# A change to a kernel

A Trainium2 kernel in Tile for eight cores. Each change is traced through the code before it is run; then its result is given, and at the end why.

## The kernel

This version passes the check below.

~~~python
import numpy as np
import ml_dtypes
import concourse.bass as bass
from concourse import mybir
from contextlib import ExitStack
F32 = mybir.dt.float32
BF = mybir.dt.bfloat16
FH = mybir.dt.float16
ALU = mybir.AluOpType
ACT = mybir.ActivationFunctionType
AX = mybir.AxisListType
NS = 4
HN = 392
MAGIC = 1536.0
ALPHA = 37.0 / 64.0
BETA = 56.0
SUM_LO, SUM_HI = 1e-30, 1e34
def input_shard_spec():
    return {"x": (("core_a", "core_b", "hbm"), None, None, None)}
def _dct_const():
    n = 28
    v = np.arange(n)[:, None].astype(np.float64)
    j = np.arange(n)[None, :].astype(np.float64)
    f = np.cos(np.pi * (0.5 + j) * v / n) / np.sqrt(n) * np.where(v != 0, np.sqrt(2.0), 1.0)
    m = np.einsum("kh,vw->hwkv", f, f).reshape(784, 784)
    return np.ascontiguousarray(m.reshape(8, 98, 784).transpose(1, 0, 2)).astype(np.float16)
def _pack():
    p = np.arange(128)
    g = (p % 64) // 2
    parts = [("gm", (g[:, None] == g[None, :]) * 0.25, False)]
    dgm = np.zeros((128, 64))
    dgm[p, p % 64] = np.where(p < 64, 1.0, -1.0)
    parts.append(("dgm", dgm, False))
    lo = (p % 32 < 16).astype(np.float64)
    cols = np.stack([np.where(p < 64, 1.0, -1.0), lo * 2 - 1, -ALPHA * (1 - lo), (p % 32 == 16) * 1.0, lo], 1)
    parts.append(("cols", cols, False))
    parts.append(("ident", np.eye(128), True))
    pm = np.zeros((128, 4, 128))
    for hf in range(2):
        for c in range(64):
            for t in range(2):
                pm[64 * hf + c, 2 * hf + t, 32 * (c // 16) + 16 * t + c % 16] = 1.0
    parts.append(("perm", pm.reshape(128, 512), True))
    parts.append(("id64", np.abs(dgm), True))
    vm = np.zeros((128, 4, 17))
    for h in range(4):
        vm[32 * h : 32 * h + 16, h] = 1.0
    parts.append(("vmask", vm.reshape(128, 68), True))
    off, where, blocks = 0, {}, []
    for name, a, is_bf in parts:
        if is_bf:
            w = np.ascontiguousarray(a.astype(ml_dtypes.bfloat16)).view(np.float32)
        else:
            w = a.astype(np.float32)
        where[name] = (off, w.shape[1], is_bf)
        blocks.append(w)
        off += w.shape[1]
    return np.ascontiguousarray(np.concatenate(blocks, 1)), where
def kernel(tc, ins, outs):
    nc = tc.nc
    out = outs[0]
    ins = {k: v[tuple(slice(None) for _ in v.shape)] for k, v in ins.items()}
    x = ins["x"]
    V, S, G, PE = nc.vector, nc.scalar, nc.gpsimd, nc.tensor
    pack_np, where = _pack()
    d_pack = nc.inline_tensor(pack_np, name="c_pack")
    d_dct = nc.inline_tensor(_dct_const(), name="c_dct")
    with ExitStack() as es:
        cp = es.enter_context(tc.tile_pool(name="cp", bufs=1))
        wp = es.enter_context(tc.tile_pool(name="wp", bufs=2))
        pp = es.enter_context(tc.tile_pool(name="pp", bufs=4))
        psS = es.enter_context(tc.tile_pool(name="psS", bufs=2, space=bass.MemoryType.PSUM))
        psP = es.enter_context(tc.tile_pool(name="psP", bufs=3, space=bass.MemoryType.PSUM))
        psO = es.enter_context(tc.tile_pool(name="psO", bufs=1, space=bass.MemoryType.PSUM))
        def ct(name, shape, dt=F32):
            return cp.tile(shape, dt, name=name)
        def pst(shape, dt=F32):
            return psP.tile(shape, dt, tag="pre", name="pre")
        xH = ct("xH", [128, NS, HN], BF)
        xD = ct("xD", [128, NS, 784], BF)
        xv = x.rearrange("s c h w -> c s (h w)")
        def ld_h(eng, a, b):
            if b == a + 1:
                eng.dma_start(out=xH[:, a], in_=xv[:, a].rearrange("c (f n) -> f c n", f=2))
            else:
                for f in range(2):
                    eng.dma_start(out=xH[64 * f : 64 * f + 64, a:b], in_=xv[:, a:b, f * HN : f * HN + HN])
        def ld_d(eng, a, b):
            if b == a + 1:
                eng.dma_start(out=xD[:, a], in_=xv[:, a].unsqueeze(0).to_broadcast([2, 64, 784]))
            else:
                for f in range(2):
                    eng.dma_start(out=xD[64 * f : 64 * f + 64, a:b], in_=xv[:, a:b])
        pack = ct("pack", [128, pack_np.shape[1]])
        w0n = ct("w0n", [128, 2, 576], BF)
        fc1n = ct("fc1n", [16, 2, 64], BF)
        fc2n = ct("fc2n", [128, 2, 16], BF)
        fc2T = ct("fc2T", [17, 2, 2, 128], BF)
        w1n = ct("w1n", [128, 576], BF)
        wn = ct("wn", [96, 2, 2, 64], BF)
        won = ct("won", [64, 2, 64], BF)
        rows = ct("rows", [1, 404], BF)
        dct = ct("dct", [98, 8, 784], FH)
        ld_h(nc.sync, 0, 1)
        nc.scalar.dma_start(out=pack[:], in_=d_pack[:, :])
        ld_d(nc.sync, 0, 1)
        nc.gpsimd.dma_start(out=fc1n[:], in_=ins["L0_conv_fc1_w"].unsqueeze(1).to_broadcast([16, 2, 64]))
        nc.gpsimd.dma_start(out=fc2n[:], in_=ins["L0_conv_fc2_w"].rearrange("(k p) j -> p k j", p=128))
        b2 = ins["L0_conv_fc2_b"].rearrange("(one k p) -> one k p", one=1, k=2)
        nc.gpsimd.dma_start(out=fc2T[16:17, :, 0, :], in_=b2)
        nc.sync.dma_start(out=w0n[:], in_=ins["L0_conv_weight"].rearrange("(kp k2) o i a b -> (k2 o) kp (i a b)", k2=2))
        nc.gpsimd.dma_start(out=fc2T[16:17, :, 1, 0:64], in_=b2[:, :, 64:128])
        nc.gpsimd.dma_start(out=fc2T[16:17, :, 1, 64:128], in_=b2[:, :, 0:64])
        nc.scalar.dma_start(out=w1n[:], in_=ins["L1_conv_weight"].rearrange("o i a b -> o (i a b)").unsqueeze(0).to_broadcast([2, 64, 576]))
        RO = {"b": (0, 192), "gw": (192, 64), "gb": (256, 64), "bo": (320, 64), "sw": (384, 4), "sp": (388, 4), "sn": (392, 4)}
        for nm, key in (("sw", "L1_conv_w_scale"), ("sp", "L1_conv_ps_scale_p"), ("sn", "L1_conv_ps_scale_n"), ("b", "L3_conv_b_proj"), ("gw", "L3_conv_gn_w"), ("gb", "L3_conv_gn_b"), ("bo", "L3_conv_b_out")):
            o, n = RO[nm]
            nc.gpsimd.dma_start(out=rows[:, o : o + n], in_=ins[key].unsqueeze(0))
        ld_h(nc.sync, 1, 2)
        ld_d(nc.sync, 1, 2)
        for b in range(2):
            nc.sync.dma_start(out=wn[:, b], in_=ins["L3_conv_w_proj"][96 * b : 96 * b + 96].unsqueeze(1).to_broadcast([96, 2, 64]))
        nc.sync.dma_start(out=won[:], in_=ins["L3_conv_w_out"].unsqueeze(1).to_broadcast([64, 2, 64]))
        nc.sync.dma_start(out=dct[:], in_=d_dct[:, :, :])
        ld_h(nc.sync, 2, 4)
        ld_d(nc.sync, 2, 4)
        def cview(name):
            o, n, is_bf = where[name]
            v = pack[:, o : o + n]
            return v.bitcast(BF) if is_bf else v
        gm, dgm, cols, ident, id64 = (cview(n) for n in ("gm", "dgm", "cols", "ident", "id64"))
        perm = cview("perm").rearrange("p (k m) -> p k m", k=4)
        vmask = cview("vmask").rearrange("p (h d) -> p h d", h=4)
        sgn, sabs, kaug, vaug = (cols[:, i : i + 1] for i in range(4))
        X0 = [ct(f"X0_{s}", [128, 30, 32], FH) for s in range(2)]
        X1 = [ct(f"X1_{s}", [128, 30, 32], FH) for s in range(2)]
        AG = [ct(f"AG_{s}", [128, 6, 64], FH) for s in range(2)]
        HB = [ct(f"HB_{s}", [17, 1], FH) for s in range(NS)]
        VT = [ct(f"VT_{s}", [128, 32], FH) for s in range(2)]
        kR = [ct(f"kR_{s}", [128, 128], FH) for s in range(NS)]
        PBR = [ct(f"PBR_{s}", [128, 896], BF) for s in range(2)]
        epsv = ct("epsv", [1, 2])
        one1 = ct("one1", [1, 128])
        oneb = ct("oneb", [1, 128], BF)
        mhalf = ct("mhalf", [128, 1])
        magic_c = ct("magic_c", [128, 1])
        nbeta = ct("nbeta", [128, 1])
        G.memset(mhalf[:], -0.5)
        V.memset(epsv[:, 0:1], 0.0)
        V.memset(epsv[:, 1:2], 1e-5)
        V.memset(one1[:], 1.0)
        V.memset(oneb[:], 1.0)
        V.memset(magic_c[:], MAGIC)
        V.memset(nbeta[:], -BETA)
        for s in range(NS):
            V.memset(HB[s][:], 1.0)
        for i in range(2):
            for b in (X0[i], X1[i]):
                V.memset(b[:, :, 0:2], 0.0)
                V.memset(b[:, :, 30:32], 0.0)
            V.memset(X0[i][:, 0:1], 0.0)
            V.memset(X0[i][:, 28:30], 0.0)
            V.memset(X1[i][:, 29:30], 0.0)
            V.memset(AG[i][64:128, 3:6], 0.0)
            V.memset(VT[i][:], 0.0)
            G.memset(PBR[i][:, 784:896], 1.0)
        for s in range(NS):
            V.memset(kR[s][:], 0.0)
        fc1T = ct("fc1T", [128, 16], FH)
        W1 = ct("W1", [128, 6, 128], BF)
        sw32 = ct("sw32", [128, 12])
        sp32 = ct("sp32", [128, 4])
        sc1 = ct("sc1", [128, 4])
        DG = ct("DG", [128, 4, 64], BF)
        corr = ct("corr", [128, 1])
        WQ = ct("WQ", [128, 3, 4, 32], BF)
        brow = ct("brow", [1, 3, 4, 32], BF)
        bq = ct("bq", [128, 3])
        bq4 = ct("bq4", [128, 1])
        bvb = ct("bvb", [128, 4, 17], FH)
        WoT = ct("WoT", [128, 2, 64], BF)
        OT = [ct(f"OT_{s}", [128, 4, 128], BF) for s in range(2)]
        gwb = ct("gwb", [128, 4])
        def prep0():
            p = pst([128, 16], BF)
            PE.transpose(p[:], fc1n[:].rearrange("j d c -> j (d c)"), ident[0:16, 0:16])
            V.tensor_scalar(fc1T[:], p[:], 0.5, None, ALU.mult)
            p = pst([16, 2, 128], BF)
            for k in range(2):
                PE.transpose(p[:, k], fc2n[:, k], ident[:])
            V.tensor_copy(fc2T[0:16, :, 0, :], p[:])
            V.tensor_copy(fc2T[0:16, :, 1, 0:64], p[:, :, 64:128])
            V.tensor_copy(fc2T[0:16, :, 1, 64:128], p[:, :, 0:64])
        def prep1():
            p = pst([128, 12])
            PE.matmul(p[:], oneb[:], rows[:, 384:396], start=True, stop=True)
            V.tensor_copy(sw32[:], p[:])
            V.tensor_copy(sp32[0:64], sw32[0:64, 4:8])
            V.tensor_copy(sp32[64:128], sw32[64:128, 8:12])
            thr = ct("thr", [128, 3, 4])
            for i in range(3):
                V.tensor_scalar(thr[:, i], sw32[:, 0:4], 0.5 + i, None, ALU.mult)
            w1s = ct("w1s", [128, 4, 144], BF)
            V.tensor_scalar(w1s[:].rearrange("p g f -> p (g f)"), w1n[:], sgn, None, ALU.mult)
            wc = ct("wc", [128, 3, 4, 144], BF)
            for g in range(4):
                for i in range(3):
                    V.tensor_scalar(wc[:, i, g], w1s[:, g], thr[:, i, g : g + 1], None, ALU.is_ge if i == 1 else ALU.is_gt)
            yield
            V.tensor_tensor(wc[:, 0], wc[:, 0], wc[:, 1], ALU.add)
            wr = ct("wr", [128, 4, 144], BF)
            V.tensor_tensor(wr[:], wc[:, 0], wc[:, 2], ALU.add)
            w1q = ct("w1q", [128, 6, 4, 2, 16], BF)
            G.memset(w1q[:, 3:6, :, 1], 0.0)
            wr5 = wr[:].rearrange("p g (c a b) -> p b g c a", a=3, b=3)
            for t in range(3):
                for b in range(3):
                    V.tensor_copy(w1q[:, (0 if t < 2 else 3) + b, :, t % 2], wr5[:, b, :, :, t])
            yield
            for half in range(2):
                p = pst([128, 3, 128], BF)
                for i in range(3):
                    PE.transpose(p[:, i], w1q[:, 3 * half + i].rearrange("p g t c -> p (g t c)"), ident[:])
                S.copy(W1[:, 3 * half : 3 * half + 3], p[:])
            V.reciprocal(sc1[:], sp32[:])
            V.tensor_tensor(sc1[:], sw32[:, 0:4], sc1[:], ALU.mult)
            for g in range(4):
                V.tensor_scalar(DG[:, g], dgm, sp32[:, g : g + 1], None, ALU.mult)
            spd = ct("spd", [128, 4])
            V.tensor_tensor(spd[:], sw32[:, 8:12], sw32[:, 4:8], ALU.subtract)
            V.tensor_reduce(corr[:], spd[:], AX.X, ALU.add)
            V.tensor_scalar(corr[:], corr[:], MAGIC, None, ALU.mult)
        def prep3():
            p = pst([128, 2, 96], BF)
            for b in range(2):
                PE.transpose(p[:, b], wn[:, b].rearrange("r d c -> r (d c)"), ident[0:96, 0:96])
            V.memset(WQ[:, 1:3, :, 16:32], 0.0)
            pv = p[:].rearrange("p b (hh m d) -> p (b hh) m d", hh=2, m=3)
            V.tensor_copy(WQ[:, :, :, 0:16], pv.rearrange("p h m d -> p m h d"))
            V.tensor_copy(WQ[:, 0, :, 16:32], pv[:, :, 0])
            V.memset(brow[:], 0.0)
            rb = rows[:, 0:192].rearrange("o (h m d) -> o m h d", h=4, m=3)
            V.tensor_copy(brow[:, :, :, 0:16], rb)
            V.tensor_copy(brow[:, 0, :, 16:32], rb[:, 0])
            yield
            pb = pst([128, 6 + 68])
            for m in range(3):
                PE.matmul(pb[:, m : m + 1], brow[:, m].rearrange("o h d -> o (h d)"), oneb[:, 0:1], start=m == 0, stop=False, skip_group_check=True)
            for i, nm in enumerate(("gw", "gb", "bo")):
                o, n = RO[nm]
                PE.matmul(pb[:, 3 + i : 4 + i], dup[:, i], oneb[:, 0:1], start=False, stop=False, skip_group_check=True)
            PE.matmul(pb[:, 6:74], oneb[:], brow[:, 2, :, 0:17].rearrange("o h d -> o h d"), start=False, stop=True, skip_group_check=True)
            V.tensor_copy(bq[:], pb[:, 0:3])
            V.tensor_tensor(bq[:, 1:2], bq[:, 1:2], kaug, ALU.add)
            V.tensor_tensor(bq[:, 2:3], bq[:, 2:3], vaug, ALU.add)
            V.tensor_scalar(bq4[:], bq[:, 0:1], 4.0, None, ALU.mult)
            V.tensor_copy(gwb[:, 0:3], pb[:, 3:6])
            V.tensor_scalar(gwb[:, 3:4], pb[:, 5:6], 0.5, None, ALU.mult)
            V.memset(bvb[:], 1.0)
            V.tensor_copy(bvb[:, :, 0:16], pb[:, 6:74].rearrange("p (h d) -> p h d", d=17)[:, :, 0:16])
            p = pst([128, 64], BF)
            PE.transpose(p[:], won[:].rearrange("o d c -> o (d c)"), ident[0:64, 0:64])
            V.memset(WoT[:], 0.0)
            for k in range(2):
                V.tensor_copy(WoT[64 * k : 64 * k + 64, k], p[64 * k : 64 * k + 64])
                V.memset(OT[k][64:128, 3], 0.0)
        dup = ct("dup", [1, 3, 128], BF)
        def prep_dup():
            V.tensor_copy(dup[:].rearrange("o k (d c) -> o k d c", d=2), rows[:, 192:384].rearrange("o (k c) -> o k c", k=3).unsqueeze(2).to_broadcast([1, 3, 2, 64]))
        def stats(xin):
            st = wp.tile([128, 6], F32, name="st", bufs=4)
            V.bn_stats(st[:], xin)
            mv = wp.tile([128, 2], F32, name="mv", bufs=4)
            V.bn_aggr(mv[:], st[:])
            V.scalar_tensor_tensor(mv[:, 1:2], mv[:, 0:1], mv[:, 0:1], mv[:, 1:2], ALU.mult, ALU.add)
            yield
            pg = pst([128, 2])
            PE.matmul(pg[:], one1[:], epsv[:], start=True, stop=False)
            PE.matmul(pg[:], gm, mv[:], start=False, stop=True)
            g2 = wp.tile([128, 2], F32, name="g2", bufs=4)
            V.tensor_copy(g2[:], pg[:])
            var = wp.tile([128, 1], F32, name="var", bufs=4)
            V.scalar_tensor_tensor(var[:], g2[:, 0:1], g2[:, 0:1], g2[:, 1:2], ALU.mult, ALU.subtract, reverse1=True)
            r = wp.tile([128, 1], F32, name="r", bufs=4)
            G.tensor_tensor(r[:], var[:], mhalf[:], ALU.pow)
            nm = wp.tile([128, 1], F32, name="nm", bufs=4)
            V.scalar_tensor_tensor(nm[:], g2[:, 0:1], -1.0, r[:], ALU.mult, ALU.mult)
            yield
            return r, nm, mv
        x1 = [ct(f"x1_{s}", [128, HN]) for s in range(NS)]
        x2 = [ct(f"x2_{s}", [128, HN]) for s in range(NS)]
        x3 = [ct(f"x3_{s}", [128, HN]) for s in range(NS)]
        y3 = [ct(f"y3_{s}", [128, HN]) for s in range(NS)]
        oH = ct("oH", [128, NS, HN], BF)
        okc = ct("okc", [128, NS])
        def stage0(s):
            X = X0[s % 2]
            r, nm, mv = yield from stats(xH[:, s])
            pl = wp.tile([128, 1], FH, name="pl")
            V.tensor_scalar(pl[:], mv[:, 0:1], r[:, 0:1], nm[:, 0:1], ALU.mult, ALU.add)
            ph = pst([16, 1])
            PE.matmul(ph[:], fc1T[:], pl[:], start=True, stop=True)
            V.tensor_scalar(HB[s][0:16], ph[:], 0.0, None, ALU.max)
            py = pst([128, 4])
            for kp in range(2):
                for o in range(2):
                    i = 2 * kp + o
                    PE.matmul(py[:, i : i + 1], fc2T[:, kp, o], HB[s][:], start=i == 0, stop=i == 3, skip_group_check=True)
            mx = wp.tile([128, 1], F32, name="mx")
            V.tensor_reduce(mx[:], py[:], AX.X, ALU.max)
            ey = wp.tile([128, 4], F32, name="ey")
            V.tensor_scalar(ey[:], py[:], mx[:, 0:1], None, ALU.subtract)
            S.activation(ey[:], ey[:], ACT.Exp, scale=0.25)
            xd = xD[:, s].rearrange("p (h w) -> p h w", w=28)
            V.tensor_scalar(X[0:64, 1:29, 2:30], xd[0:64], r[0:64, 0:1], nm[0:64, 0:1], ALU.mult, ALU.add)
            V.tensor_scalar(X[64:128, 0:28, 2:30], xd[64:128], r[64:128, 0:1], nm[64:128, 0:1], ALU.mult, ALU.add)
            yield
            sm = wp.tile([128, 1], F32, name="sm")
            V.tensor_reduce(sm[:], ey[:], AX.X, ALU.add)
            V.reciprocal(sm[:], sm[:])
            dg = wp.tile([128, 2, 64], FH, name="dg")
            for kp in range(2):
                V.tensor_scalar(dg[:, kp], id64, ey[:, 2 * kp : 2 * kp + 1], sm[:, 0:1], ALU.mult, ALU.mult)
            pa = pst([128, 6, 64])
            w0v = w0n[:].rearrange("p kp (i a) -> p kp i a", a=9)
            for t in range(2):
                for dx in range(3):
                    for kp in range(2):
                        PE.matmul(pa[64 * t : 64 * t + 64, dx], w0v[:, kp, :, 3 * t + dx], dg[:, kp], start=dx == 0 and kp == 0, stop=t == 1 and dx == 2 and kp == 1, skip_group_check=True)
            for dx in range(3):
                for kp in range(2):
                    PE.matmul(pa[0:64, 3 + dx], w0v[:, kp, :, 6 + dx], dg[:, kp], start=False, stop=dx == 2 and kp == 1, skip_group_check=True)
            ag = AG[s % 2]
            V.tensor_copy(ag[:, 0:3], pa[:, 0:3])
            (S.copy if s == 0 else V.tensor_copy)(ag[0:64, 3:6], pa[0:64, 3:6])
            yield
            pc = pst([128, HN])
            for sl in range(6):
                for hf in range(2):
                    r0 = 14 * hf + (2 if sl >= 3 else 0)
                    c0 = sl % 3 + 1
                    PE.matmul(pc[64 * hf : 64 * hf + 64], ag[:, sl], X[:, r0 : r0 + 14, c0 : c0 + 28], start=sl == 0, stop=sl == 5)
            V.tensor_tensor(x1[s][:], pc[:], xH[:, s], ALU.add)
            yield
        def stage1(s):
            X = X1[s % 2]
            r, nm, _ = yield from stats(x1[s][:])
            xp = wp.tile([128, 14, 28], FH, name="xp")
            V.tensor_scalar(xp[:], x1[s][:].rearrange("p (h w) -> p h w", w=28), r[:, 0:1], nm[:, 0:1], ALU.mult, ALU.add)
            pA = pst([128, 15, 28])
            PE.matmul(pA[:, 0:14], perm[:, 1], xp[:], start=True, stop=False, skip_group_check=True)
            PE.matmul(pA[:, 1:15], perm[:, 0], xp[:], start=False, stop=False, skip_group_check=True)
            PE.matmul(pA[:, 14:15], perm[:, 3], xp[:, 0:1], start=False, stop=True, skip_group_check=True)
            pB = pst([128, 14, 28])
            PE.matmul(pB[:], perm[:, 2], xp[:], start=True, stop=False, skip_group_check=True)
            PE.matmul(pB[:, 0:13], perm[:, 3], xp[:, 1:14], start=False, stop=True, skip_group_check=True)
            V.tensor_copy(X[:, 0:15, 2:30], pA[:])
            (S.copy if s < 2 else V.tensor_copy)(X[:, 15:29, 2:30], pB[:])
            yield
            qs = [wp.tile([128, 4, HN], FH, name="q", bufs=3) for _ in range(2)]
            items = [(hf, g) for hf in range(2) for g in range(4)]
            n_ev = 0
            for i0 in range(0, 8, 3):
                grp = items[i0 : i0 + 3]
                pcs = [pst([128, HN]) for _ in grp]
                for sl in range(6):
                    for (hf, g), pc in zip(grp, pcs):
                        r0 = 14 * hf + (2 if sl >= 3 else 0)
                        c0 = sl % 3 + 1
                        PE.matmul(pc[:], W1[32 * g : 32 * g + 32, sl], X[32 * g : 32 * g + 32, r0 : r0 + 14, c0 : c0 + 28], start=sl == 0, stop=sl == 5)
                for (hf, g), pc in zip(grp, pcs):
                    if n_ev % 2 and s < 2:
                        S.activation(qs[hf][:, g], pc[:], ACT.Identity, scale=sc1[:, g : g + 1], bias=magic_c[:, 0:1])
                    else:
                        V.tensor_scalar(qs[hf][:, g], pc[:], sc1[:, g : g + 1], MAGIC, ALU.mult, ALU.add)
                    n_ev += 1
                    if g == 3:
                        V.tensor_scalar(qs[hf][:], qs[hf][:], MAGIC + 127.0, MAGIC - 128.0, ALU.min, ALU.max)
                yield
            pq = pst([128, HN])
            for g in range(4):
                for hf in range(2):
                    PE.matmul(pq[64 * hf : 64 * hf + 64], DG[:, g], qs[hf][:, g], start=g == 0, stop=g == 3)
            V.scalar_tensor_tensor(x2[s][:], pq[:], corr[:, 0:1], x1[s][:], ALU.add, ALU.add)
            yield
        def stage2(s):
            xb = wp.tile([128, HN], BF, name="xb")
            (S.copy if s < 2 else G.tensor_copy)(xb[:], x2[s][:])
            pt = pst([98, 4, 128], BF)
            for b in range(4):
                PE.transpose(pt[:, b], xb[:, 98 * b : 98 * b + 98], ident[:])
            xT = wp.tile([98, 4, 128], BF, name="xT")
            (S.copy if s < 2 else V.tensor_copy)(xT[:], pt[:])
            yield
            r, nm, _ = yield from stats(x2[s][:])
            pd = pst([128, HN])
            for i in range(8):
                hf, b = divmod(i, 4)
                for ch in range(2):
                    PE.matmul(pd[64 * ch : 64 * ch + 64], xT[:, b, 64 * hf : 64 * hf + 64], dct[:, i, ch * HN : ch * HN + HN], start=i == 0, stop=i == 7)
            V.scalar_tensor_tensor(x3[s][:], pd[:], r[:, 0:1], x2[s][:], ALU.mult, ALU.add)
            V.scalar_tensor_tensor(x3[s][0:64, 0:1], nm[0:64], 28.0, x3[s][0:64, 0:1], ALU.mult, ALU.add)
            yield
        kT = [ct(f"kT_{s}", [128, 784], FH) for s in range(NS)]
        qA = [ct(f"qA_{s}", [128, 784], FH) for s in range(NS)]
        VV = [ct(f"VV_{s}", [128, 6, 4, 17], BF) for s in range(NS)]
        VR = [ct(f"VR_{s}", [128, 4, 17], BF) for s in range(NS)]
        def stage3(s):
            r, nm, _ = yield from stats(x3[s][:])
            a = wp.tile([128, 2], F32, name="a3")
            b = wp.tile([128, 1], F32, name="b3")
            V.tensor_tensor(a[:, 0:1], r[:], gwb[:, 0:1], ALU.mult)
            V.scalar_tensor_tensor(b[:], nm[:], gwb[:, 0:1], gwb[:, 1:2], ALU.mult, ALU.add)
            xn = wp.tile([128, HN], FH, name="xn3")
            V.tensor_scalar(xn[:], x3[s][:], a[:, 0:1], b[:, 0:1], ALU.mult, ALU.add)
            yield
            for m in range(2):
                for hf in range(2):
                    p = pst([128, HN])
                    PE.matmul(p[:], WQ[64 * hf : 64 * hf + 64, m].rearrange("p h d -> p (h d)"), xn[64 * hf : 64 * hf + 64], start=True, stop=True)
                    c = slice(hf * HN, hf * HN + HN)
                    if m == 0:
                        q0 = wp.tile([128, HN], FH, name="q0")
                        if s == 0 and hf:
                            S.activation(q0[:], p[:], ACT.Identity, scale=4.0, bias=bq4[:, 0:1])
                        else:
                            V.tensor_scalar(q0[:], p[:], 4.0, bq4[:, 0:1], ALU.mult, ALU.add)
                        V.scalar_tensor_tensor(qA[s][:, c], q0[:], sabs, q0[:], ALU.mult, ALU.max)
                    elif s == 0:
                        S.activation(kT[s][:, c], p[:], ACT.Identity, bias=bq[:, 1:2])
                    else:
                        V.tensor_scalar(kT[s][:, c], p[:], bq[:, 1:2], None, ALU.add)
                yield
            pv = [pst([128, 3, 68]) for _ in range(2)]
            for j in range(3):
                for hf in range(2):
                    PE.matmul(pv[hf][:, j], xn[64 * hf : 64 * hf + 64, 128 * j : 128 * j + 128], WQ[64 * hf : 64 * hf + 64, 2, :, 0:17], start=j == 0, stop=j == 2, skip_group_check=True)
            for hf in range(2):
                V.tensor_tensor(VV[s][:, 3 * hf : 3 * hf + 3].rearrange("p j h d -> p j (h d)"), pv[hf][:], bvb[:].rearrange("p h d -> p (h d)").unsqueeze(1).to_broadcast([128, 3, 68]), ALU.add)
            yield
            vt = VT[s % 2]
            for hf in range(2):
                pr = pst([128, 8])
                PE.matmul(pr[:], WQ[64 * hf : 64 * hf + 64, 2].rearrange("p h d -> p (h d)"), xn[64 * hf : 64 * hf + 64, 384:392], start=True, stop=True)
                V.tensor_scalar(vt[:, 8 * hf : 8 * hf + 8], pr[:], bq[:, 2:3], None, ALU.add)
            vtt = wp.tile([128, 32], FH, name="vtt")
            V.transpose(vtt[:], vt[:])
            V.tensor_tensor(VR[s][:], vtt[:, 0:17].unsqueeze(1).to_broadcast([128, 4, 17]), vmask, ALU.mult)
            for h in range(4):
                G.tensor_copy(kR[s][32 * h : 32 * h + 32, 32 * h : 32 * h + 16].rearrange("p (f n) -> p f n", f=2), kT[s][32 * h : 32 * h + 32].rearrange("p (f n) -> p f n", f=2)[:, :, 384:392])
            yield
            G.tensor_scalar(a[:, 1:2], a[:, 0:1], 1.0, None, ALU.add)
            G.tensor_scalar(y3[s][:], x3[s][:], a[:, 1:2], b[:, 0:1], ALU.mult, ALU.add)
            yield
        IH = ((0, 384, 0), (384, 784, 3))
        def attn(s):
            po = psO.tile([128, 7, 68], F32, tag="O", name="po")
            def av_rem(pb):
                for it in range(7):
                    PE.matmul(po[:, it], pb[:, 128 * it : 128 * it + 128], VR[s][:].rearrange("p h d -> p (h d)"), start=it == 0, stop=False, skip_group_check=True)
            def av(pb, h0, j, ih):
                c0, c1, it0 = IH[ih]
                for k in range(2):
                    h = h0 + k
                    for c in range(0, c1 - c0, 128):
                        n = min(128, c1 - c0 - c)
                        PE.matmul(po[0:n, it0 + c // 128, 17 * h : 17 * h + 17], pb[:, k, c : c + n], VV[s][:, j, h], start=False, stop=False, skip_group_check=True)
            pend = []
            units = [None] + [(h0, j, ih) for j in range(6) for h0 in (0, 2) for ih in range(2)]
            for u in units:
                p = psS.tile([128, 2, 512], F32, tag="S", name="ps")
                if u is None:
                    for k in range(2):
                        PE.matmul(p[:, k, 0:HN], kR[s][:], qA[s][:, k * HN : k * HN + HN], start=True, stop=True)
                    pb = PBR[s % 2]
                    S.activation(pb[:, 0:784].rearrange("p (f n) -> p f n", f=2), p[:, :, 0:HN], ACT.Exp, bias=nbeta[:, 0:1])
                    pend.append(lambda pb=pb: av_rem(pb))
                else:
                    h0, j, ih = u
                    c0, c1, _ = IH[ih]
                    k0 = (j // 3) * HN + 128 * (j % 3)
                    for k in range(2):
                        h = h0 + k
                        PE.matmul(p[:, k, 0 : c1 - c0], kT[s][32 * h : 32 * h + 32, k0 : k0 + 128], qA[s][32 * h : 32 * h + 32, c0:c1], start=True, stop=True)
                    pb = pp.tile([128, 2, 400], BF, name="pb", tag="pb")
                    S.activation(pb[:, :, 0 : c1 - c0], p[:, :, 0 : c1 - c0], ACT.Exp, bias=nbeta[:, 0:1])
                    pend.append(lambda pb=pb, h0=h0, j=j, ih=ih: av(pb, h0, j, ih))
                if len(pend) > 1:
                    pend.pop(0)()
                yield
            pend.pop(0)()
            pov = po[:].rearrange("p t (h d) -> p (t h) d", d=17)
            sums = wp.tile([128, 28], F32, name="sums")
            V.tensor_copy(sums[:], pov[:, :, 16])
            rs = wp.tile([128, 28], F32, name="rs")
            V.reciprocal(rs[:], sums[:])
            on = wp.tile([128, 28, 16], BF, name="on")
            V.tensor_tensor(on[:], pov[:, :, 0:16], rs[:].unsqueeze(2).to_broadcast([128, 28, 16]), ALU.mult)
            onv = on[:].rearrange("p th d -> p (th d)")
            yield
            pt = pst([128, 4, 128], BF)
            for i in range(4):
                n = 128 if i < 3 else 64
                PE.transpose(pt[0:n, i], onv[:, 128 * i : 128 * i + n], ident[:])
            oT = OT[s % 2]
            V.tensor_copy(oT[:, 0:3], pt[:, 0:3])
            V.tensor_copy(oT[0:64, 3, 0:16], pt[0:64, 3, 0:16])
            yield
            pw = pst([128, HN])
            pieces = [(0, 0, 128), (1, 128, 256), (2, 256, 384), (3, 384, 392), (3, 392, 512), (4, 512, 640), (5, 640, 768), (6, 768, 784)]
            seen = [False, False]
            for it, t0, t1 in pieces:
                par, hf = it % 2, t0 // HN
                PE.matmul(pw[64 * hf : 64 * hf + 64, t0 - HN * hf : t1 - HN * hf], WoT[:, par], oT[:, it // 2, t0 - 128 * it : t1 - 128 * it], start=not seen[hf], stop=t1 in (HN, 784), skip_group_check=True)
                seen[hf] = True
            th = wp.tile([128, HN], FH, name="th")
            S.activation(th[:], pw[:], ACT.Tanh, scale=0.5, bias=gwb[:, 3:4])
            zb = wp.tile([128, HN], F32, name="zb")
            V.tensor_scalar(zb[:], pw[:], gwb[:, 2:3], 0.5, ALU.add, ALU.mult)
            V.scalar_tensor_tensor(zb[:], th[:], 1.0, zb[:], ALU.add, ALU.mult)
            V.tensor_tensor(oH[:, s], zb[:], y3[s][:], ALU.add)
            t1_ = wp.tile([128, 28], F32, name="t1_")
            V.tensor_scalar(t1_[:], sums[:], SUM_LO, None, ALU.is_gt)
            V.scalar_tensor_tensor(t1_[:], sums[:], SUM_HI, t1_[:], ALU.is_lt, ALU.mult)
            V.tensor_reduce(okc[:, s : s + 1], t1_[:], AX.X, ALU.min)
            yield
        def chain(*gens):
            for g in gens:
                yield from g
        def run(g):
            for _ in g:
                pass
        def weave(*gens):
            gens = list(gens)
            while gens:
                for g in list(gens):
                    try:
                        next(g)
                    except StopIteration:
                        gens.remove(g)
        def prep_rest():
            prep_dup()
            yield
            yield from prep3()
        prep0()
        weave(stage0(0), prep1())
        weave(chain(stage1(0), stage2(0)), prep_rest(), stage0(1))
        weave(stage3(0), stage1(1))
        for s in range(NS):
            work = []
            if s + 1 < NS:
                work += [stage2(s + 1), stage3(s + 1)]
            if s + 2 < NS:
                work += [stage0(s + 2), stage1(s + 2)]
            weave(attn(s), chain(*work[:2]), chain(*work[2:]))
        every = ct("every", [128, 8, NS * HN], BF)
        with tc.collective(replica_groups=[list(range(8))], shared_outs=[every[:]], sems=1) as cc:
            (recv,) = cc.sems
            cc.remote_dma_broadcast_einops(every[:], oH[:].rearrange("p s n -> p (s n)"), remote_sem=recv, repeat="R p f -> S p R f")
            cc.wait_inc(recv, 16, acquire=[every[:]])
        ov = out.rearrange("b c h w -> c b (h w)")
        for r in range(0, 8, 2):
            for hf in range(2):
                nc.sync.dma_start(out=ov[:, 4 * r : 4 * r + 8, hf * HN : hf * HN + HN], in_=every[64 * hf : 64 * hf + 64, r : r + 2].rearrange("p r (s n) -> p (r s) n", s=NS))
~~~

## The check

Each version is built for the chip and then run in the instruction-level simulator with its race detector on. The run must end, and the outputs must be finite and agree with the reference within bounds. A version can fail by a data race, a semaphore race, a deadlock, NaN or inf, wrong values, a read of memory that it has not written, or a refusal by the build. The simulator fills memory that was never written with NaN and refuses most reads of bytes that still belong to an earlier tile. Tile gives a tile its slot at its first write; tiles of one tag take their slots in the order in which the code first writes them, while other ready work may be reordered; a deadlock over slots is found when the kernel is built.

## Change 1, to the kernel above

~~~diff
--- before.py
+++ after.py
@@ -14,6 +14,7 @@
 MAGIC = 1536.0
 ALPHA = 37.0 / 64.0
 BETA = 56.0
+AUG = BETA / (16 * ALPHA)
 SUM_LO, SUM_HI = 1e-30, 1e34
 def input_shard_spec():
     return {"x": (("core_a", "core_b", "hbm"), None, None, None)}
@@ -32,7 +33,7 @@
     dgm[p, p % 64] = np.where(p < 64, 1.0, -1.0)
     parts.append(("dgm", dgm, False))
     lo = (p % 32 < 16).astype(np.float64)
-    cols = np.stack([np.where(p < 64, 1.0, -1.0), lo * 2 - 1, -ALPHA * (1 - lo), (p % 32 == 16) * 1.0, lo], 1)
+    cols = np.stack([np.where(p < 64, 1.0, -1.0), lo * 2 - 1, -ALPHA * (1 - lo), (p % 32 == 16) * 1.0, AUG * (1 - lo), 2 * AUG * (1 - lo), p < 64, p >= 64], 1)
     parts.append(("cols", cols, False))
     parts.append(("ident", np.eye(128), True))
     pm = np.zeros((128, 4, 128))
@@ -69,8 +70,8 @@
         cp = es.enter_context(tc.tile_pool(name="cp", bufs=1))
         wp = es.enter_context(tc.tile_pool(name="wp", bufs=2))
         pp = es.enter_context(tc.tile_pool(name="pp", bufs=4))
-        psS = es.enter_context(tc.tile_pool(name="psS", bufs=2, space=bass.MemoryType.PSUM))
-        psP = es.enter_context(tc.tile_pool(name="psP", bufs=3, space=bass.MemoryType.PSUM))
+        psS = es.enter_context(tc.tile_pool(name="psS", bufs=1, space=bass.MemoryType.PSUM))
+        psP = es.enter_context(tc.tile_pool(name="psP", bufs=4, space=bass.MemoryType.PSUM))
         psO = es.enter_context(tc.tile_pool(name="psO", bufs=1, space=bass.MemoryType.PSUM))
         def ct(name, shape, dt=F32):
             return cp.tile(shape, dt, name=name)
@@ -95,33 +96,30 @@
         w0n = ct("w0n", [128, 2, 576], BF)
         fc1n = ct("fc1n", [16, 2, 64], BF)
         fc2n = ct("fc2n", [128, 2, 16], BF)
-        fc2T = ct("fc2T", [17, 2, 2, 128], BF)
+        fc2T = ct("fc2T", [17, 256], BF)
         w1n = ct("w1n", [128, 576], BF)
         wn = ct("wn", [96, 2, 2, 64], BF)
         won = ct("won", [64, 2, 64], BF)
         rows = ct("rows", [1, 404], BF)
         dct = ct("dct", [98, 8, 784], FH)
+        RO = {"b": (0, 192), "gw": (192, 64), "gb": (256, 64), "bo": (320, 64), "sw": (384, 4), "sp": (388, 4), "sn": (392, 4)}
         ld_h(nc.sync, 0, 1)
         nc.scalar.dma_start(out=pack[:], in_=d_pack[:, :])
         ld_d(nc.sync, 0, 1)
-        nc.gpsimd.dma_start(out=fc1n[:], in_=ins["L0_conv_fc1_w"].unsqueeze(1).to_broadcast([16, 2, 64]))
-        nc.gpsimd.dma_start(out=fc2n[:], in_=ins["L0_conv_fc2_w"].rearrange("(k p) j -> p k j", p=128))
-        b2 = ins["L0_conv_fc2_b"].rearrange("(one k p) -> one k p", one=1, k=2)
-        nc.gpsimd.dma_start(out=fc2T[16:17, :, 0, :], in_=b2)
-        nc.sync.dma_start(out=w0n[:], in_=ins["L0_conv_weight"].rearrange("(kp k2) o i a b -> (k2 o) kp (i a b)", k2=2))
-        nc.gpsimd.dma_start(out=fc2T[16:17, :, 1, 0:64], in_=b2[:, :, 64:128])
-        nc.gpsimd.dma_start(out=fc2T[16:17, :, 1, 64:128], in_=b2[:, :, 0:64])
-        nc.scalar.dma_start(out=w1n[:], in_=ins["L1_conv_weight"].rearrange("o i a b -> o (i a b)").unsqueeze(0).to_broadcast([2, 64, 576]))
-        RO = {"b": (0, 192), "gw": (192, 64), "gb": (256, 64), "bo": (320, 64), "sw": (384, 4), "sp": (388, 4), "sn": (392, 4)}
+        nc.scalar.dma_start(out=fc1n[:], in_=ins["L0_conv_fc1_w"].unsqueeze(1).to_broadcast([16, 2, 64]))
+        nc.sync.dma_start(out=fc2n[:], in_=ins["L0_conv_fc2_w"].rearrange("(k p) j -> p k j", p=128))
+        nc.scalar.dma_start(out=w0n[:], in_=ins["L0_conv_weight"].rearrange("(kp k2) o i a b -> (k2 o) kp (i a b)", k2=2))
+        nc.sync.dma_start(out=w1n[:], in_=ins["L1_conv_weight"].rearrange("o i a b -> o (i a b)").unsqueeze(0).to_broadcast([2, 64, 576]))
+        nc.gpsimd.dma_start(out=fc2T[16:17, :], in_=ins["L0_conv_fc2_b"].unsqueeze(0))
         for nm, key in (("sw", "L1_conv_w_scale"), ("sp", "L1_conv_ps_scale_p"), ("sn", "L1_conv_ps_scale_n"), ("b", "L3_conv_b_proj"), ("gw", "L3_conv_gn_w"), ("gb", "L3_conv_gn_b"), ("bo", "L3_conv_b_out")):
             o, n = RO[nm]
             nc.gpsimd.dma_start(out=rows[:, o : o + n], in_=ins[key].unsqueeze(0))
         ld_h(nc.sync, 1, 2)
         ld_d(nc.sync, 1, 2)
+        nc.sync.dma_start(out=dct[:], in_=d_dct[:, :, :])
         for b in range(2):
             nc.sync.dma_start(out=wn[:, b], in_=ins["L3_conv_w_proj"][96 * b : 96 * b + 96].unsqueeze(1).to_broadcast([96, 2, 64]))
         nc.sync.dma_start(out=won[:], in_=ins["L3_conv_w_out"].unsqueeze(1).to_broadcast([64, 2, 64]))
-        nc.sync.dma_start(out=dct[:], in_=d_dct[:, :, :])
         ld_h(nc.sync, 2, 4)
         ld_d(nc.sync, 2, 4)
         def cview(name):
@@ -131,27 +129,28 @@
         gm, dgm, cols, ident, id64 = (cview(n) for n in ("gm", "dgm", "cols", "ident", "id64"))
         perm = cview("perm").rearrange("p (k m) -> p k m", k=4)
         vmask = cview("vmask").rearrange("p (h d) -> p h d", h=4)
-        sgn, sabs, kaug, vaug = (cols[:, i : i + 1] for i in range(4))
+        sgn, sabs, kaug, vaug, qaug, qaug2 = (cols[:, i : i + 1] for i in range(6))
+        k2mask = cols[:, 6:8]
         X0 = [ct(f"X0_{s}", [128, 30, 32], FH) for s in range(2)]
         X1 = [ct(f"X1_{s}", [128, 30, 32], FH) for s in range(2)]
         AG = [ct(f"AG_{s}", [128, 6, 64], FH) for s in range(2)]
         HB = [ct(f"HB_{s}", [17, 1], FH) for s in range(NS)]
         VT = [ct(f"VT_{s}", [128, 32], FH) for s in range(2)]
         kR = [ct(f"kR_{s}", [128, 128], FH) for s in range(NS)]
-        PBR = [ct(f"PBR_{s}", [128, 896], BF) for s in range(2)]
+        kZ = [[ct(f"kZ_{s}_{h}", [128, 784], FH) for h in range(4)] for s in range(2)]
+        PB = [ct(f"PB_{s}", [128, 768], BF) for s in range(4)]
+        PT = [ct(f"PT_{s}", [128, 400 + 112], BF) for s in range(2)]
         epsv = ct("epsv", [1, 2])
         one1 = ct("one1", [1, 128])
         oneb = ct("oneb", [1, 128], BF)
         mhalf = ct("mhalf", [128, 1])
         magic_c = ct("magic_c", [128, 1])
-        nbeta = ct("nbeta", [128, 1])
         G.memset(mhalf[:], -0.5)
         V.memset(epsv[:, 0:1], 0.0)
         V.memset(epsv[:, 1:2], 1e-5)
         V.memset(one1[:], 1.0)
         V.memset(oneb[:], 1.0)
         V.memset(magic_c[:], MAGIC)
-        V.memset(nbeta[:], -BETA)
         for s in range(NS):
             V.memset(HB[s][:], 1.0)
         for i in range(2):
@@ -163,10 +162,17 @@
             V.memset(X1[i][:, 29:30], 0.0)
             V.memset(AG[i][64:128, 3:6], 0.0)
             V.memset(VT[i][:], 0.0)
-            G.memset(PBR[i][:, 784:896], 1.0)
-        for s in range(NS):
-            V.memset(kR[s][:], 0.0)
+            G.memset(PT[i][:, 400:512], 1.0)
+        def zero_k():
+            for s in range(NS):
+                G.memset(kR[s][:].bitcast(F32), 0.0)
+            yield
+            for i in range(2):
+                for h in range(4):
+                    G.memset(kZ[i][h][:].bitcast(F32), 0.0)
+                    yield
         fc1T = ct("fc1T", [128, 16], FH)
+        fc2D = ct("fc2D", [17, 4, 2, 64], BF)
         W1 = ct("W1", [128, 6, 128], BF)
         sw32 = ct("sw32", [128, 12])
         sp32 = ct("sp32", [128, 4])
@@ -188,9 +194,9 @@
             p = pst([16, 2, 128], BF)
             for k in range(2):
                 PE.transpose(p[:, k], fc2n[:, k], ident[:])
-            V.tensor_copy(fc2T[0:16, :, 0, :], p[:])
-            V.tensor_copy(fc2T[0:16, :, 1, 0:64], p[:, :, 64:128])
-            V.tensor_copy(fc2T[0:16, :, 1, 64:128], p[:, :, 0:64])
+            V.tensor_copy(fc2T[0:16], p[:].rearrange("j k o -> j (k o)"))
+            for k in range(4):
+                V.tensor_copy(fc2D[:, k], fc2T[:, 64 * k : 64 * k + 64].unsqueeze(1).to_broadcast([17, 2, 64]))
         def prep1():
             p = pst([128, 12])
             PE.matmul(p[:], oneb[:], rows[:, 384:396], start=True, stop=True)
@@ -253,7 +259,7 @@
             V.tensor_copy(bq[:], pb[:, 0:3])
             V.tensor_tensor(bq[:, 1:2], bq[:, 1:2], kaug, ALU.add)
             V.tensor_tensor(bq[:, 2:3], bq[:, 2:3], vaug, ALU.add)
-            V.tensor_scalar(bq4[:], bq[:, 0:1], 4.0, None, ALU.mult)
+            V.tensor_scalar(bq4[:], bq[:, 0:1], 4.0, qaug, ALU.mult, ALU.add)
             V.tensor_copy(gwb[:, 0:3], pb[:, 3:6])
             V.tensor_scalar(gwb[:, 3:4], pb[:, 5:6], 0.5, None, ALU.mult)
             V.memset(bvb[:], 1.0)
@@ -277,8 +283,7 @@
             pg = pst([128, 2])
             PE.matmul(pg[:], one1[:], epsv[:], start=True, stop=False)
             PE.matmul(pg[:], gm, mv[:], start=False, stop=True)
-            g2 = wp.tile([128, 2], F32, name="g2", bufs=4)
-            V.tensor_copy(g2[:], pg[:])
+            g2 = pg
             var = wp.tile([128, 1], F32, name="var", bufs=4)
             V.scalar_tensor_tensor(var[:], g2[:, 0:1], g2[:, 0:1], g2[:, 1:2], ALU.mult, ALU.subtract, reverse1=True)
             r = wp.tile([128, 1], F32, name="r", bufs=4)
@@ -302,10 +307,8 @@
             PE.matmul(ph[:], fc1T[:], pl[:], start=True, stop=True)
             V.tensor_scalar(HB[s][0:16], ph[:], 0.0, None, ALU.max)
             py = pst([128, 4])
-            for kp in range(2):
-                for o in range(2):
-                    i = 2 * kp + o
-                    PE.matmul(py[:, i : i + 1], fc2T[:, kp, o], HB[s][:], start=i == 0, stop=i == 3, skip_group_check=True)
+            for i in range(4):
+                PE.matmul(py[:, i : i + 1], fc2D[:, i].rearrange("j d o -> j (d o)"), HB[s][:], start=i == 0, stop=i == 3, skip_group_check=True)
             mx = wp.tile([128, 1], F32, name="mx")
             V.tensor_reduce(mx[:], py[:], AX.X, ALU.max)
             ey = wp.tile([128, 4], F32, name="ey")
@@ -319,8 +322,11 @@
             V.tensor_reduce(sm[:], ey[:], AX.X, ALU.add)
             V.reciprocal(sm[:], sm[:])
             dg = wp.tile([128, 2, 64], FH, name="dg")
+            eo = wp.tile([128, 2, 2], F32, name="eo")
+            V.tensor_tensor(eo[:], ey[:].rearrange("p (a b) -> p a b", b=2), k2mask.unsqueeze(1).to_broadcast([128, 2, 2]), ALU.mult)
+            V.tensor_reduce(ey[:, 0:2], eo[:], AX.X, ALU.add)
             for kp in range(2):
-                V.tensor_scalar(dg[:, kp], id64, ey[:, 2 * kp : 2 * kp + 1], sm[:, 0:1], ALU.mult, ALU.mult)
+                V.tensor_scalar(dg[:, kp], id64, ey[:, kp : kp + 1], sm[:, 0:1], ALU.mult, ALU.mult)
             pa = pst([128, 6, 64])
             w0v = w0n[:].rearrange("p kp (i a) -> p kp i a", a=9)
             for t in range(2):
@@ -360,8 +366,8 @@
             qs = [wp.tile([128, 4, HN], FH, name="q", bufs=3) for _ in range(2)]
             items = [(hf, g) for hf in range(2) for g in range(4)]
             n_ev = 0
-            for i0 in range(0, 8, 3):
-                grp = items[i0 : i0 + 3]
+            for i0 in range(0, 8, 4):
+                grp = items[i0 : i0 + 4]
                 pcs = [pst([128, HN]) for _ in grp]
                 for sl in range(6):
                     for (hf, g), pc in zip(grp, pcs):
@@ -414,23 +420,28 @@
             xn = wp.tile([128, HN], FH, name="xn3")
             V.tensor_scalar(xn[:], x3[s][:], a[:, 0:1], b[:, 0:1], ALU.mult, ALU.add)
             yield
-            for m in range(2):
+            q0 = wp.tile([128, 784], FH, name="q0")
+            for m in (1, 0):
                 for hf in range(2):
                     p = pst([128, HN])
+                    c = slice(hf * HN, hf * HN + HN)
                     PE.matmul(p[:], WQ[64 * hf : 64 * hf + 64, m].rearrange("p h d -> p (h d)"), xn[64 * hf : 64 * hf + 64], start=True, stop=True)
-                    c = slice(hf * HN, hf * HN + HN)
                     if m == 0:
-                        q0 = wp.tile([128, HN], FH, name="q0")
                         if s == 0 and hf:
-                            S.activation(q0[:], p[:], ACT.Identity, scale=4.0, bias=bq4[:, 0:1])
+                            S.activation(q0[:, c], p[:], ACT.Identity, scale=4.0, bias=bq4[:, 0:1])
                         else:
-                            V.tensor_scalar(q0[:], p[:], 4.0, bq4[:, 0:1], ALU.mult, ALU.add)
-                        V.scalar_tensor_tensor(qA[s][:, c], q0[:], sabs, q0[:], ALU.mult, ALU.max)
-                    elif s == 0:
+                            V.tensor_scalar(q0[:, c], p[:], 4.0, bq4[:, 0:1], ALU.mult, ALU.add)
+                    elif s == 0 and hf:
                         S.activation(kT[s][:, c], p[:], ACT.Identity, bias=bq[:, 1:2])
                     else:
                         V.tensor_scalar(kT[s][:, c], p[:], bq[:, 1:2], None, ALU.add)
                 yield
+            V.tensor_scalar(qA[s][:], q0[:], sabs, qaug2, ALU.mult, ALU.add)
+            V.tensor_tensor(qA[s][:], qA[s][:], q0[:], ALU.max)
+            for h in range(4):
+                r = slice(32 * h, 32 * h + 32)
+                (V if h % 2 == 0 else G).tensor_copy(kZ[s % 2][h][r], kT[s][r])
+            yield
             pv = [pst([128, 3, 68]) for _ in range(2)]
             for j in range(3):
                 for hf in range(2):
@@ -452,43 +463,53 @@
             G.tensor_scalar(a[:, 1:2], a[:, 0:1], 1.0, None, ALU.add)
             G.tensor_scalar(y3[s][:], x3[s][:], a[:, 1:2], b[:, 0:1], ALU.mult, ALU.add)
             yield
-        IH = ((0, 384, 0), (384, 784, 3))
+        S3 = psS.tile([128, 1536], F32, tag="S", name="S3")
+        slot_n = [0]
         def attn(s):
             po = psO.tile([128, 7, 68], F32, tag="O", name="po")
-            def av_rem(pb):
-                for it in range(7):
-                    PE.matmul(po[:, it], pb[:, 128 * it : 128 * it + 128], VR[s][:].rearrange("p h d -> p (h d)"), start=it == 0, stop=False, skip_group_check=True)
-            def av(pb, h0, j, ih):
-                c0, c1, it0 = IH[ih]
-                for k in range(2):
-                    h = h0 + k
-                    for c in range(0, c1 - c0, 128):
-                        n = min(128, c1 - c0 - c)
-                        PE.matmul(po[0:n, it0 + c // 128, 17 * h : 17 * h + 17], pb[:, k, c : c + n], VV[s][:, j, h], start=False, stop=False, skip_group_check=True)
+            pt_ = PT[s % 2]
+            vrem = VR[s][:].rearrange("p h d -> p (h d)")
+            def sslot():
+                o = 768 * (slot_n[0] % 2)
+                slot_n[0] += 1
+                return o
+            def st(lhsT, o):
+                for c0, c1 in ((0, 512), (512, 768)) if o == 0 else ((0, 256), (256, 768)):
+                    PE.matmul(S3[:, o + c0 : o + c1], lhsT, qA[s][:, c0:c1], start=True, stop=True)
+            def kcols(j):
+                k0 = (j // 3) * HN + 128 * (j % 3)
+                return slice(k0, k0 + 128)
+            def av(pb, u):
+                for it in range(6):
+                    c = pb[:, 128 * it : 128 * it + 128]
+                    if u is None:
+                        PE.matmul(po[:, it], c, vrem, start=it == 0, stop=False, skip_group_check=True)
+                    else:
+                        h, j = u
+                        PE.matmul(po[:, it, 17 * h : 17 * h + 17], c, VV[s][:, j, h], start=False, stop=False, skip_group_check=True)
+            def av_tail():
+                for n, (h, j) in enumerate(units[1:]):
+                    PE.matmul(po[:, 6, 17 * h : 17 * h + 17], pt_[:, 16 * n : 16 * n + 128], VV[s][:, j, h], start=False, stop=n == 23, skip_group_check=True)
+            units = [None] + [(h, j) for j in range(6) for h in range(4)]
             pend = []
-            units = [None] + [(h0, j, ih) for j in range(6) for h0 in (0, 2) for ih in range(2)]
-            for u in units:
-                p = psS.tile([128, 2, 512], F32, tag="S", name="ps")
-                if u is None:
-                    for k in range(2):
-                        PE.matmul(p[:, k, 0:HN], kR[s][:], qA[s][:, k * HN : k * HN + HN], start=True, stop=True)
-                    pb = PBR[s % 2]
-                    S.activation(pb[:, 0:784].rearrange("p (f n) -> p f n", f=2), p[:, :, 0:HN], ACT.Exp, bias=nbeta[:, 0:1])
-                    pend.append(lambda pb=pb: av_rem(pb))
-                else:
-                    h0, j, ih = u
-                    c0, c1, _ = IH[ih]
-                    k0 = (j // 3) * HN + 128 * (j % 3)
-                    for k in range(2):
-                        h = h0 + k
-                        PE.matmul(p[:, k, 0 : c1 - c0], kT[s][32 * h : 32 * h + 32, k0 : k0 + 128], qA[s][32 * h : 32 * h + 32, c0:c1], start=True, stop=True)
-                    pb = pp.tile([128, 2, 400], BF, name="pb", tag="pb")
-                    S.activation(pb[:, :, 0 : c1 - c0], p[:, :, 0 : c1 - c0], ACT.Exp, bias=nbeta[:, 0:1])
-                    pend.append(lambda pb=pb, h0=h0, j=j, ih=ih: av(pb, h0, j, ih))
+            for n, u in enumerate(units):
+                o = sslot()
+                st(kR[s][:] if u is None else kZ[s % 2][u[0]][:, kcols(u[1])], o)
+                pb = PB[slot_n[0] % 4]
+                S.activation(pb[:], S3[:, o : o + 768], ACT.Exp)
+                pend.append(lambda pb=pb, u=u: av(pb, u))
                 if len(pend) > 1:
                     pend.pop(0)()
+                if n == 3:
+                    o = sslot()
+                    for m, (h, j) in enumerate(units[1:]):
+                        PE.matmul(S3[:, o + 16 * m : o + 16 * m + 16], kZ[s % 2][h][:, kcols(j)], qA[s][:, 768:784], start=True, stop=True, skip_group_check=True)
+                    PE.matmul(S3[:, o + 384 : o + 400], kR[s][:], qA[s][:, 768:784], start=True, stop=True, skip_group_check=True)
+                    S.activation(pt_[:, 0:400], S3[:, o : o + 400], ACT.Exp)
+                    pend.append(lambda: (PE.matmul(po[:, 6], pt_[:, 384:512], vrem, start=False, stop=False, skip_group_check=True), av_tail()))
                 yield
-            pend.pop(0)()
+            for f in pend:
+                f()
             pov = po[:].rearrange("p t (h d) -> p (t h) d", d=17)
             sums = wp.tile([128, 28], F32, name="sums")
             V.tensor_copy(sums[:], pov[:, :, 16])
@@ -543,7 +564,7 @@
             yield
             yield from prep3()
         prep0()
-        weave(stage0(0), prep1())
+        weave(stage0(0), prep1(), zero_k())
         weave(chain(stage1(0), stage2(0)), prep_rest(), stage0(1))
         weave(stage3(0), stage1(1))
         for s in range(NS):
~~~

### Trace

1. The diff, in order.
 - `AUG` and `cols`: 8 columns; index 4 becomes `AUG*(1-lo)`, 5 its double, 6 and 7 half masks.
 - Pools: `psS` 2 to 1, `psP` 3 to 4.
 - Loads: `fc2T` becomes [17, 256]; `fc1n`, `fc2n`, `w0n`, `w1n` change queue; `dct` moves earlier.
 - Constants: `kZ`, `PB`, `PT` are new; `PBR` and `nbeta` go; `zero_k` clears `kR` and `kZ`.
 - `prep0`: new `fc2D`. `prep3`: `bq4` gains `qaug`.
 - `stats`: the copy of `pg` goes, `g2 = pg`.
 - `stage0`: `py` from `fc2D`, mask and reduce through `eo`.
 - `stage1`: groups of 4 instead of 3.
 - `stage3`: wide `q0`, order (1, 0), two-step `qA`, copies to `kZ`.
 - `attn`: one `S3` of 1536 columns, 768-column slots, a shared tail.

2. Constants. `cols` is stacked from bool and float rows, so it becomes float. The tuple unpacks columns 0 to 5, and `k2mask` is 6:8. Old column 4 had no reader. AUG = 56/(16·0.578125) = 6.054.

3. PSUM space. `S3` is 1536·4 = 6144 B, three banks. Four `pre` tiles take four banks. `po` is 7·68·4 = 1904 B, one bank. The total is 8 of 8, so it fits. In SBUF `kZ` adds 8·1568 = 12544 B and `PB` 6144 B, while the `pb` tiles and `PBR` leave; the listed large tiles stay well below 208 KiB.

4. Loads. `fc1n` and `fc2n` move from the gpsimd queue to scalar and sync. The Trainium skill's DMA page says a cast needs the gpsimd queue. Are the sources bf16? `w0n`, `w1n`, `wn` and `won`, all BF, already load by sync or scalar without a cast, which suggests bf16 inputs. The dtype of the two fc weights is not printed, so nothing is rested on it.

5. `fc2T` and `fc2D`. Row 16 comes from the DMA, rows 0 to 15 from `p` viewed as `j (k o)`. Each `fc2D[:, k]` holds kernel k's 64 columns twice. `py[p, i]` is then kernel i, channel p%64. The sum `sm` is taken before `ey[:, 0:2]` is overwritten. For kp=1, p=70: `eo[1]` keeps b=1, so `ey[:, 1]` is kernel 3, which is the (k2=1, kp=1) row of `w0n`. Correct.

6. `stats`. The writers are two matmuls into `pg`, a `psP` tile. The reader was SBUF `g2`; now it is `pg` itself: `V.scalar_tensor_tensor(var[:], g2[:, 0:1], g2[:, 0:1], g2[:, 1:2], ALU.mult, ALU.subtract, reverse1=True)`. Its first tensor input is `g2[:, 0:1]`, in PSUM. The scalar is a pointer into PSUM. Its second tensor input is `g2[:, 1:2]`, also in PSUM.
 Is that legal on VectorE? The Trainium skill's PSUM page says a VectorE instruction may take at most one tensor input from PSUM, and that with two the chip reads the second as zeros without an error. Pointer scalars do not count, but the two tensors here do. The exception is for the match-value pairs, which this is not. So the operand breaks a hardware rule.
 The removed `V.tensor_copy(g2[:], pg[:])` was what put both inputs into SBUF. The first use is `stage0(0)`, and every stage from 0 to 3 calls `stats`, so no schedule avoids it. If the chip ran it, `var` would be 0 − mean², and `G.tensor_tensor(r[:], var[:], mhalf[:], ALU.pow)` would take a negative number to −0.5, giving NaN.
 `nm` is different: only `g2[:, 0:1]` is PSUM, and `r` is SBUF. GpSimd touches only `var`, `mhalf` and `r`, all SBUF.

7. Slots of `psP`. Is a tile held while another is awaited? `pg` is last read by `nm`, before the next yield. `stage1` makes four tiles, writes them in order at `sl=0`, and evacuates all four before its yield; no fifth is first written meanwhile. Groups are 0–3 and 4–7, so `g == 3` clamps each half once. No cycle.

8. `stage3`. For upper rows q0 = 4q + AUG, and `qA` = max(−q0 + 2·AUG, q0) = |4q| + AUG. For lower rows qaug2 is 0 and sabs 1, so `qA` = q0. Sixteen rows times −ALPHA·AUG give −56, replacing `nbeta`. `r = slice(...)` shadows the statistics, but `a` and `b` are already formed. `kZ` rows 32h to 32h+31 are written from `kT`; the rest is zero from `zero_k`, which runs in the first weave, before `stage3(0)`. The bitcasts cover 64 and 392 words, whole counts.

9. `kZ[s % 2]` is rewritten by `stage3(s+2)`, woven with `attn(s+1)`, after `attn(s)` is issued. The Tile dependency orders that overwrite after the reads.

10. `S3` banks. With o=0 matmuls write 0:512 and 512:768; with o=768 they write 768:1024 and 1024:1536. None crosses a bank. The two slots share bank 1: does PE collide with the Exp read? Tile serialises two engines on one bank within a tensor. A start in bank 1 clears bits of the other slot but not data, and each group is one matmul, so nothing is lost.

11. `attn` trips. n=0 to 3 take PB 1, 2, 3, 0 at o = 0, 768, 0, 768. The tail takes o=0, columns 0 to 399 in bank 0. n=4 takes PB 2 at 768. `pend` after n=3 is [av3, tail]; n=4 pops av3, n=5 pops the tail, and the last two are run by `for f in pend`. PB0 is rewritten at n=6, after av3 was issued. Each pass uses 26 slots, so every `attn` starts at o=0.

12. `po`. Unit None starts at `it == 0` and clears the bank; `po[:, 6]` is first written by the tail with `vrem`, overwriting. `av_tail` at n=23 reads 368:496, inside 512, with 400:512 set to one. Partitions 16 to 127 of tile 6 hold unrelated but finite sums, and the output pieces use only 16 of them. The zero columns of `kR` now give exp(0)=1, and `vmask` removes them. Closed.

13. Ranking. The attention rewrite, the augmented bias and the slots hold up. The fault is step 6: a VectorE instruction with two PSUM tensor inputs, certain and met in the first stage. A check on operands refuses it at the build; if nothing refuses it, the same line yields a negative variance and NaN. The forecast is a refusal of that operand pair, with NaN as the second choice.

Verdict before the run: the build refuses it (chance of passing: 30 in 100).

### Result

The version was refused by the build.

~~~text
ValueError: I-315: both tensor inputs of this Vector instruction are in PSUM, and the engine takes the second as zeros. Copy one of them to SBUF first
I-315 was traced at kernel.py:319
~~~

## Trying a fix

Step 6 found this fault. I-315 names one Vector instruction with both tensor inputs in PSUM: in `stats`, `var` takes `g2[:, 0:1]` and `g2[:, 1:2]`, and `g2 = pg` made both PSUM. A repair must supply an SBUF operand; restoring the copy serves `var` and `nm` alike.

~~~diff
--- before.py
+++ after.py
@@ -284,5 +284,6 @@
             PE.matmul(pg[:], one1[:], epsv[:], start=True, stop=False)
             PE.matmul(pg[:], gm, mv[:], start=False, stop=True)
-            g2 = pg
+            g2 = wp.tile([128, 2], F32, name="g2", bufs=4)
+            V.tensor_copy(g2[:], pg[:])
             var = wp.tile([128, 1], F32, name="var", bufs=4)
             V.scalar_tensor_tensor(var[:], g2[:, 0:1], g2[:, 0:1], g2[:, 1:2], ALU.mult, ALU.subtract, reverse1=True)
~~~

The copy puts both inputs of `var` into SBUF, as in the passing version, and adds only 4 buffers, each with 8 bytes of data per partition. No other Vector line pairs two PSUM tensors: `zb`, `x1`, `x2` and `on` each read one. The remaining risk is a second fault hidden so far, in the dtype of the moved fc loads, the shared bank of `S3`, or the overlapping tail reads of `PT`. None was found in the trace. Chance of passing: 72 in 100.

The patched version passed the check.

The run confirms that restoring the copy lets the build and the rest of the check pass; the patched version was not run on a chip. The patch cures the fault for the check, giving up only the change's removal of the copy. "must supply an SBUF operand" is too strong: one PSUM tensor input with pointer scalars is also legal. No second place needs mending.

## Why change 1 failed

The deciding rule is in the message and in the Trainium skill's PSUM page: a VectorE instruction takes at most one tensor input from PSUM, and pointer scalars do not count. Before the change, `V.tensor_copy(g2[:], pg[:])` put both columns into SBUF ahead of every reader in `stats`.

On a chip. The build refuses this version, so no program exists and nothing reaches a chip.

The trace in hindsight. Step 6 decided it, naming the instruction, the operand pair and the removed copy. The NaN it gives as a second choice was not run.

Step 7 is right in its read order and in "No cycle", but it is not a complete slot proof: it examines `stats` and `stage1` and leaves out the other `pst` tiles. The patched version, with the same four `psP` slots, settles that doubt for the check.

Step 11's `PB` numbers hold only for `s` 0 and 2. After 26 slots an odd pass begins at `PB` 3, with every index shifted by two, and the order of writes and reads is the same.

Step 12 is wrong in "use only 16 of them": the output pieces use partitions 0 to 15 of tile 6 and none of 16 to 127. Its conclusion stands.

Step 4 left the dtype of the two fc weights open; the patched version keeps those queues and builds, so the doubt closes for the check.

To carry over. When a change drops a PSUM-to-SBUF copy and aliases the name to the PSUM tile, check every later VectorE reader of that name for two tensor inputs now in PSUM, not counting pointer scalars.
